# A change to a kernel

A Trainium2 kernel in raw Bass. Each change is traced through the code before it is run; then its result is given, and at the end why.

## The kernel

This version passes the check below. Parts that the changes do not touch are left out, as marked.

~~~python
import concourse.bass as bass
from concourse import mybir
from contextlib import ExitStack
P = 128
def bass_gnn_then_routed_ffn(
    nc: bass.Bass,
    x: bass.AP,
    src: bass.AP,
    dst: bass.AP,
    edge_weight: bass.AP,
    gnn_W1: bass.AP,
    gnn_b1: bass.AP,
# ... lines 13 to 21 left out
):
    f32, i32, i16 = mybir.dt.float32, mybir.dt.int32, mybir.dt.int16
    ALU, ACT, AX = mybir.AluOpType, mybir.ActivationFunctionType, mybir.AxisListType
    N, C = x.shape
    E = dst.shape[0]
    HID = ffn_W1.shape[1]
# ... lines 28 to 37 stand in the diff
    NH = NG // HALF
    NB = -(-N // P)
# ... lines 40 to 45 stand in the diff
    HA = (NB - LATE) // 2
    CLEAR = AGG * 17 // 32
    GCH = -(-NG // P)
    AHEAD = 4
    TBL = NG + AHEAD * HALF
    FULL_ROWS = E // GE
    LAST_EDGES = E - FULL_ROWS * GE
    FIRST_GATHERS = [max(1, -(-(E - (NG - 1 - u) * GE) // P)) if E < (NG - u) * GE else T for u in range(HALF)]
    FEWER = [T - n for n in FIRST_GATHERS] + [0] * HALF
    BODY = (GCH - 1) * P
    TAILG = NG - BODY
    NT = NB + NX - 1
    QB = 4
    RING = 2 * QB
    LB = 7
    PAY = HID + C
    FAR = float(NT * P)
    PG = P + NX
    PERB = 512 // PG
    FUSED = 2 * PERB
    EPS = 1e-5
    PACK = 14
    KWIN = (N - 1) // W
    LNT = 7
    LNR = LNT * P
# ... lines 71 to 81 stand in the diff
    pay_d = nc.dram_tensor("pay_scratch", [NPAD, PAY], f32, kind="Internal").ap()
    ctx = ExitStack()
    with ctx:
        def sb(name, shape, dt=f32):
            return ctx.enter_context(nc.sbuf_tensor(name, shape, dt))
        def ps(name, shape):
            return ctx.enter_context(nc.psum_tensor(name, shape, f32))
        def sem(name):
# ... lines 90 to 102 stand in the diff
        wg1 = sb("wg1", [P, KC, C])
        wg2 = sb("wg2", [P, KC, C])
        w1 = sb("w1", [P, KC, HID])
        identg = sb("identg", [P, KH, PG])
        b1col = sb("b1col", [P, KH])
        brow = sb("brow", [P, 2 * C + NX])
        zb = sb("zb", [P, C])
        ident = sb("ident", [P, P])
# ... lines 111 to 113 left out
        zeros = sb("zeros", [P, KC, P])
        stage = sb("stage", [P, KC, P])
# ... lines 116 to 118 left out
        HT = work[:, 0:HID].rearrange("p (k n) -> p k n", k=KH)
# ... lines 120 to 150 left out
        iota_p = sb("iota_p", [P, P])
        iota_w, tnum = iota_p[:, 0:W], iota_p[:, 0:NT]
# ... lines 153 to 163 left out
        def gvec(n, dt=f32):
            v = flat[:, 6 * RW + n * GCH:6 * RW + (n + 1) * GCH]
            return v if dt is f32 else v.bitcast(dt)
# ... lines 167 to 174 left out
        wdk = flat[:, 0:NX * KH * C].rearrange("p (k xc) -> p k xc", k=KH)
        o1 = NX * KH * C
        bd = flat[:, o1:o1 + NX * C]
        o2 = o1 + NX * C
# ... lines 179 to 181 left out
        lane_is = flat[:, o3:o3 + 2 * LB * P].rearrange("p (s b n) -> p s b n", s=2, b=LB)
        o4 = o3 + 2 * LB * P
        in_tile = work[:, 0:2 * LB * NT].rearrange("p (s b n) -> p s b n", s=2, b=LB)
        tile_is = flat[:, o4:o4 + 2 * LB * NT].rearrange("p (s b n) -> p s b n", s=2, b=LB)
        HTx = work[:, 0:2 * HID].rearrange("p (b k n) -> p b k n", b=2, k=KH)
        assert KC == 2 and max(o3 + QB * PAY, o4 + 2 * LB * NT) <= KC * AGG and 6 * RW + 8 * GCH <= KC * AGG
        assert 8 * GCH * P <= 16 * C and 7 * NB * NX + 16 * NB <= SLOTS * T * C
        pA = ps("pA", [P, 2, 512])
        pZ = ps("pZ", [P, 512])
        pT = ps("pT", [P, 512])
# ... lines 192 to 205 stand in the diff
        s_const = sem("constants_ready")
        NCONST = 10 + sum(n > 0 for n in FEWER)
        s_rows_clear = sem("edge_rows_padded")
        s_rows = [sem(f"edge_rows_loaded_{n}") for n in ("src", "dst", "weight")]
        s_w = sem("weights_loaded")
        s_tchain = sem("dve_table_step")
        s_float = sem("edge_rows_float")
        s_rel = sem("edge_rows_relative")
        s_tT = sem("table_transposed")
        s_tcopied = sem("table_copied")
        s_gvec = sem("group_vectors_ready")
# ... lines 217 to 233 left out
        s_aggclear = sem("aggT_cleared")
        s_blkclear = sem("aggT_block_cleared")
        s_idx = [sem(f"indices_staged_{l}") for l in range(2)]
# ... lines 237 to 242 stand in the diff
        s_ovadd = [sem(f"overflow_added_{l}") for l in range(2)]
        s_ovc = [sem(f"overflow_window_moved_{l}") for l in range(2)]
        s_stage = [sem(f"block_staged_{l}") for l in range(2)]
# ... lines 246 to 298 left out
        def need(eng, semaphore, value):
            if isinstance(value, int) and value < 1:
                return
            eng.wait_ge(semaphore, value)
        def hold(eng, semaphore, value):
            if isinstance(value, int) and value < 1:
                return
            eng.wait_ge(semaphore, value)
            if not isinstance(value, int):
                eng.sem_inc(s_held[eng.engine], 1)
        class Steps:
            def __init__(self, eng, semaphore):
                self.eng, self.sem, self.base, self.n = eng, semaphore, 0, 0
            def then(self, ins, own=False):
                self.n += 1
                ins.then_inc(self.sem, 1)
                (hold if own else need)(self.eng, self.sem, self.base + self.n)
# ... lines 316 to 340 left out
        def _(sp):
            tables = ((rsrc_i, src, s_rows[0]), (rdst_i, dst, s_rows[1]), (rwgt, edge_weight, s_rows[2]))
            def body(to, frm, done):
                sp.dma_start(to[:, 0:GCH - 1, :],
                             frm[0:BODY * GE].rearrange("(c p e) -> p c e", p=P, e=GE)).then_inc(done, 16)
            def tail(to, frm, done):
                sp.dma_start(to[0:FULL_ROWS - BODY, GCH - 1, :],
                             frm[BODY * GE:FULL_ROWS * GE].rearrange("(p e) -> p e", e=GE)).then_inc(done, 16)
                sp.dma_start(to[FULL_ROWS - BODY:FULL_ROWS - BODY + 1, GCH - 1, 0:LAST_EDGES],
                             frm[FULL_ROWS * GE:E].rearrange("(a e) -> a e", a=1)).then_inc(done, 16)
# ... lines 351 to 357 left out
            for to, frm in ((wg1, gnn_W1), (wg2, gnn_W2), (w1, ffn_W1),
                            (identg[:, :, P:PG], ffn_Wg)):
                sp.dma_start(to[:, :, :], frm.rearrange("(k p) n -> p k n", p=P)).then_inc(s_w, 16)
# ... lines 361 to 369 left out
            with sp.Fori(0, NB) as b:
                sp.wait_ge(s_elu[0], b + 3)
                sp.dma_start(h1_d[block_of(b), :], hout).then_inc(s_h1st, 16)
# ... lines 373 to 407 left out
            sp.dma_start(bd, ffn_bd.rearrange("x (a c) -> a (x c)", a=1).to_broadcast([P, NX * C])).then_inc(s_wd, 16)
# ... lines 409 to 414 left out
        def _(pool):
            pool.memset(rdst_i[0:TAILG, GCH - 1, :], N - 1).then_inc(s_rows_clear, 1)
            pool.memset(rsrc_i[0:TAILG, GCH - 1, :], 0).then_inc(s_rows_clear, 1)
            pool.memset(rwgt[0:TAILG, GCH - 1, :], 0.0).then_inc(s_rows_clear, 1)
# ... lines 419 to 427 left out
            for t in (tdst, twgt, tsrc):
                pool.memset(t[:, :, NG:TBL], 0.0).then_inc(s_tbl_clear, 1)
# ... lines 430 to 434 left out
            for u in range(HALF):
                if FEWER[u]:
                    pool.memset(rows[:, u, FIRST_GATHERS[u]:T, :], 0.0).then_inc(s_const, 1)
            def gathers(layer, source, h, quarter, first=False):
                half = quarter % 2
                for u in range(HALF):
                    s = half * HALF + u
                    if u == 0:
                        hold(pool, s_idx[layer], h + 1)
                    hold(pool, s_mm[layer], HALF * h + u + 1)
                    for t in range(FIRST_GATHERS[u] if first else T):
                        at = idx[:, quarter, u, t:t + 1]
                        pool.indirect_dma_start(rows[:, s, t, :], None, source,
                                                bass.IndirectOffsetOnAxis(at, 0))\
                            .then_inc(s_gath[layer][s], 16)
            def halves(layer, source, low, high):
                for h in range(low, high):
                    gathers(layer, source, h, h % 4)
            def rounds(layer, source, low, high):
                with pool.Fori(low // 4, high // 4) as r:
# ... lines 455 to 473 stand in the diff
                hold(pool, s_ids, t + 1)
                pool.indirect_dma_start(payx[:, q, :], None, pay_d,
                                        bass.IndirectOffsetOnAxis(ids[:, r:r + 1], 0)).then_inc(s_pg[q], 16)
# ... lines 477 to 479 left out
            def scatter(t, q, r):
                hold(pool, s_o, t + 3)
# ... lines 482 to 499 left out
        def _(act):
            def copy_table(n):
                c = n % GCH
                cnt = P if c < GCH - 1 else TAILG
# ... lines 504 to 510 stand in the diff
               .then_inc(s_aggclear, 1)
            for n in range(3 * GCH):
                copy_table(n)
            act.wait_ge(s_const, NCONST)
            act.wait_ge(s_grow, 1)
# ... lines 516 to 521 stand in the diff
                act.activation(stage[:, :, :], aggT[:, :, block_of(j)],
                               ACT.Copy).then_inc(s_stage[layer], 1)
            def exponent(layer, j):
# ... lines 525 to 529 left out
            def tick1(j, h):
# ... lines 531 to 533 left out
                if flows(0, j):
                    hold(act, s_stage[0], j + 2)
                    act.activation(aggT[:, :, block_of(j)], zeros[:, :, :], ACT.Copy).then_inc(s_blkclear, 1)
            def tick2(j, h):
# ... lines 538 to 549 left out
                act.activation(payh[:, FUSED * P:], pT[:, C:C + (KH - FUSED) * P], ACT.Copy).then_inc(s_payc, 1)
# ... lines 551 to 556 left out
            def chunk_rows(c):
                at = c * LNR - ((c + 3) >> 4) * LNSHORT - ((c + 2) >> 4) * LNR
                return bass.ds(at if isinstance(c, int) else nc.s_assert_within(
                    at, 0, N - LNR, skip_runtime_bounds_check_because="the last chunk ends at the last row"), LNR)
            def load_chunk(c, buf):
                act.dma_start(xc[buf], x[chunk_rows(c), :].rearrange("(p t) f -> p t f", t=LNT)).then_inc(s_xin, 16)
            def row_root(pair, s):
                act.wait_ge(s_var, pair + 1)
                act.activation(std[:, s:s + 2, :], mv[:, s:s + 2, :, 1], ACT.Sqrt, bias=epsc[:, :]).then_inc(s_std, 1)
            def row_normalise(pair, s):
                act.wait_ge(s_nmr, pair + 1)
                for n in range(2):
                    for t in range(T):
                        last = act.activation(rows[:, s + n, t, :], rows[:, s + n, t, :], ACT.Identity,
                                              bias=nmr[:, s + n, t:t + 1], scale=rstd[:, s + n, t:t + 1])
                    last.then_inc(s_na, 1)
# ... lines 573 to 575 left out
            def chunk_normalise(c, buf):
                act.wait_ge(s_xnmr, c + 1)
                for t in range(LNT):
                    last = act.activation(xc[buf][:, t, :], xc[buf][:, t, :], ACT.Identity,
                                          bias=xnmr[:, t:t + 1], scale=xrstd[:, t:t + 1])
                last.then_inc(s_xna, 1)
            def chunk_store(c, buf):
                hold(act, s_xna, c + 1)
                act.dma_start(xn_d[chunk_rows(c), :].rearrange("(p t) f -> p t f", t=LNT), xc[buf])\
# ... lines 585 to 609 stand in the diff
            for half in range(2):
                raw_half(RAWI - 1, half, False)
            act.wait_ge(s_xin, 16 * (LNC + 1))
            act.preload_act_table(ACT.Exp)
            for layer in range(2):
# ... lines 615 to 620 stand in the diff
                ticks(act, start, end, lambda j: (tick1, tick2)[layer](j, NH))
                if layer == 0:
                    tick1(NB, None)
            act.wait_ge(s_dlog, 1)
            act.activation(gate(1)[:, LATE:, :], gate(0)[:, LATE:, :], ACT.Exp).then_inc(s_gexp, 1)
# ... lines 626 to 630 left out
            act.activation(gate(1)[:, 0:LATE, :], gate(0)[:, 0:LATE, :], ACT.Exp).then_inc(s_gexp, 1)
            NUM = per_node(12)
            for c in range(NB // LB):
# ... lines 634 to 641 left out
            act.activation(stage[0:NB, 0, :], pG, ACT.Copy).then_inc(s_gTc, 1)
            def copy_half(t, b2):
                act.wait_ge(s_eT, t + 1)
                act.wait_ge(s_y, t + 1)
                act.activation(HTx[:, b2, 0:KH // 2, :],
                               (pB, pC)[b2][:, 0:512].rearrange("p (k n) -> p k n", k=KH // 2),
                               ACT.Copy).then_inc(s_eTa, 1)
# ... lines 649 to 653 left out
        def _(dve):
# ... lines 655 to 657 left out
            v.memset(aggT[:, 1, 0:CLEAR], 0.0).then_inc(s_aggclear, 1)
            def stage_idx(layer, h, at):
                to = idx[:, bass.ds(at, 1), :, :].rearrange("p a g t -> p (a g) t")
                v.tensor_copy(to, tsrc[:, :, bass.ds(h * HALF, HALF)].rearrange("p t g -> p g t"))\
                 .then_inc(s_idx[layer], 1)
            def tables():
                parts = ((P, slice(0, GCH - 1)), (TAILG, slice(GCH - 1, GCH)))
                dve.wait_ge(s_rows[0], 3 * 16)
                for n, c in parts:
                    v.tensor_copy(rsrc[0:n, c, :], rsrc_i[0:n, c, :]).then_inc(s_float, 1)
                dve.wait_ge(s_rows[1], 3 * 16)
# ... lines 669 to 675 stand in the diff
                dve.wait_ge(s_tcopied, GCH)
                dve.wait_ge(s_tbl_clear, 3)
                for at in range(AHEAD):
                    stage_idx(0, at, at)
                for c in range(GCH):
                    n = P if c < GCH - 1 else TAILG
                    v.tensor_scalar(rrel[0:n, c, :], rdst[0:n, c, :], LO[0:n, c:c + 1], None, ALU.subtract)\
# ... lines 683 to 697 stand in the diff
            dve.wait_ge(s_grow, 1)
            LOr, HIr, NVf, INC, STA = grow(1, i32), grow(0), grow(2), grow(3), grow(4)
            tc.then(v.tensor_copy(LOr[:, 0:NG], pROW[0]))
            tc.then(v.tensor_copy(NVf[:, 0:NG], pROW[1]))
            tc.then(v.tensor_scalar(HIr[:, 0:NG], NVf[:, 0:NG], float(W), float(W - 1), ALU.mult, ALU.add))
            tc.then(v.tensor_tensor(HIr[:, 0:NG], HIr[:, 0:NG], pROW[0], ALU.add))
            tc.then(v.tensor_scalar(HIr[:, 0:NG], HIr[:, 0:NG], float(N - 1), None, ALU.min))
            tc.then(v.tensor_tensor_scan(INC[:, 0:NG], NVf[:, 0:NG], NVf[:, 0:NG], 0.0, ALU.add, ALU.bypass))
            tc.then(v.tensor_tensor(STA[:, 0:NG], INC[:, 0:NG], NVf[:, 0:NG], ALU.subtract))
# ... lines 707 to 713 stand in the diff
            A, B, R = grow(5), grow(6), grow(7, i32)
            FL = grow(2)
            FLX = (grow(1), grow(2))
            A1 = grow(7)
            tc.then(v.memset(work[0:1, 5 * GCH * P:7 * GCH * P], -float(P)))
            tc.then(v.tensor_reduce(A[:, 0:NH], HIr[:, 0:NG].rearrange("o (h g) -> o h g", g=HALF),
                                    axis=AX.X, op=ALU.max))
            d = 1
            while d <= NH:
                tc.then(v.tensor_tensor(B[:, 0:NH + 1], A[:, 0:NH + 1], A[:, d:d + NH + 1], ALU.max))
                A, B, d = B, A, 2 * d
            tc.then(v.tensor_copy(R[:, 0:NH], A[:, 1:NH + 1]))
            tc.then(v.tensor_scalar(R[:, 0:NH], R[:, 0:NH], 7, None, ALU.arith_shift_right))
# ... lines 727 to 735 stand in the diff
            tc.then(v.tensor_tensor(FL[:, 0:NH], INC4[:, :, HALF - 1], STA4[:, :, 0], ALU.subtract))
            tc.then(v.tensor_scalar(FL[:, 0:NH], FL[:, 0:NH], 1.0, 65536.0, ALU.min, ALU.mult))
            tc.then(v.memset(FL[:, NH:NH + 1], 0.0))
            tc.then(v.tensor_copy(FLX[0][:, 0:NH + 1], FL[:, 0:NH + 1]))
            for word, ends, to in ((0, A1, 3), (1, A, 0)):
                F = FLX[word]
                tc.then(v.tensor_tensor(F[:, 1:NH + 1], F[:, 1:NH + 1], ends[:, 0:NH], ALU.add))
                tc.then(v.scalar_tensor_tensor(out=F[:, 2:NH + 1], in0=ends[:, 0:NH - 1], scalar=256.0,
                                               in1=F[:, 2:NH + 1], op0=ALU.mult, op1=ALU.add))
                tc.then(v.tensor_copy(regs[0:1, :, to], F[:, 0:NH + 1]))
# ... lines 746 to 751 stand in the diff
            dve.sem_inc(s_o, 2)
            dve.wait_ge(s_const, NCONST)
            dve.wait_ge(s_tcopied, 3 * GCH)
# ... lines 755 to 766 stand in the diff
                    with dve.Fori(ws, we) as w:
                        k = within(w - ws + 1, 1, KWIN)
                        v.tensor_scalar(cur[:, :], tdst[:, :, bass.ds(g, 1)].rearrange("p t g -> p (t g)"),
                                        woff[:, bass.ds(k, 1)], None, ALU.subtract).then_inc(s_ovc[layer], 1)
                        dve.wait_ge(s_ovc[layer], w + 1)
                        for t in range(T):
                            last = v.tensor_scalar(Sov[:, t, :], iota_w[:, :], cur[:, t:t + 1],
                                                   twgt[:, t, bass.ds(g, 1)], ALU.is_equal, ALU.mult)
                        last.then_inc(s_ovS[layer], 1)
                        dve.wait_ge(s_ovmm[layer], w + 1)
                        at = within(base + k * W, 0, N - 1)
                        far = aggT[:, :, bass.ds(at, W)]
# ... lines 779 to 809 stand in the diff
                    for t in range(T):
                        last = v.bn_stats(stats[:, s + n, t, :], rows[:, s + n, t, :])
                last.then_inc(s_st, 1)
                hold(dve, s_st, pair + 1)
                for n in range(2):
                    for t in range(T):
                        last = v.bn_aggr(mv[:, s + n, t, :], stats[:, s + n, t, :])
                last.then_inc(s_var, 1)
            def row_scales(pair, s):
                dve.wait_ge(s_std, pair + 1)
                v.reciprocal(rstd[:, s:s + 2, :], std[:, s:s + 2, :]).then_inc(s_rstd, 1)
                dve.wait_ge(s_rstd, pair + 1)
                v.scalar_tensor_tensor(out=nmr[:, s:s + 2, :], in0=mv[:, s:s + 2, :, 0], scalar=-1.0,
                                       in1=rstd[:, s:s + 2, :], op0=ALU.mult, op1=ALU.mult).then_inc(s_nmr, 1)
            def chunk_statistics(c, buf):
                dve.wait_ge(s_xin, 16 * (c + 1))
                for t in range(LNT):
                    last = v.bn_stats(xstats[:, t, :], xc[buf][:, t, :])
                last.then_inc(s_xs, 1)
                hold(dve, s_xs, c + 1)
                for t in range(LNT):
                    last = v.bn_aggr(xmv[:, t, :], xstats[:, t, :])
                last.then_inc(s_xvar, 1)
            def chunk_scales(c):
# ... lines 834 to 836 left out
                v.scalar_tensor_tensor(out=xnmr[:, :], in0=xmv[:, :, 0], scalar=-1.0, in1=xrstd[:, :],
                                       op0=ALU.mult, op1=ALU.mult).then_inc(s_xnmr, 1)
# ... lines 839 to 857 left out
            def logits_before(j):
# ... lines 859 to 862 left out
                v.tensor_tensor(lgpart[:, 1, :], pLG, brow[:, 2 * C:2 * C + NX], ALU.add).then_inc(s_lgp, 1)
                dve.wait_ge(s_lgp, j + 1)
                v.tensor_tensor(LG[:, bass.ds(j * -1 + (NB + DEPTH), 1), :].rearrange("p b e -> p (b e)"), lgpart[:, 0, :],
                                lgpart[:, 1, :], ALU.add).then_inc(s_lg, 1)
            def tick2(j, between=None):
# ... lines 868 to 873 left out
                if flows(3, j):
                    dve.wait_ge(s_xT, j + 1)
                    dve.wait_ge(s_hT, j + 1)
                    v.tensor_copy(xnT, pT[:, 0:C].rearrange("p (k n) -> p k n", k=KC)).then_inc(s_xTc, 1)
                if flows(4, j):
                    dve.wait_ge(s_hT, j + 1)
                    dve.wait_ge(s_gelu, j + 1)
                    v.tensor_tensor(hid, pB[:, :].rearrange("p (k n) -> p k n", k=KH),
                                    b1col[:, :].unsqueeze(2).to_broadcast([P, KH, P]), ALU.add).then_inc(s_hb, 1)
                if flows(1, j):
                    bc.then(elu(1, j, zb[:, :]))
                if flows(2, j):
# ... lines 886 to 888 left out
                    v.tensor_scalar(xn2, x1, bmv[:, 0:1], bstd[:, 1:2], ALU.subtract, ALU.mult).then_inc(s_xn2, 1)
                if flows(1, j):
# ... lines 891 to 893 left out
                    v.tensor_tensor(x1, zb[:, :], xb, ALU.add).then_inc(s_elu[1], 1)
# ... lines 895 to 897 left out
            for layer in range(2):
                if layer:
                    dve.wait_ge(s_blkclear, NB)
                    dve.wait_ge(s_xin, 16 * (LNC + 1))
                    dve.wait_ge(s_w, 8 * 16)
                    for s in range(SLOTS):
                        dve.wait_ge(s_gath[0][s], 16 * (T * ITERS - FEWER[s]))
                    for at in range(AHEAD):
# ... lines 906 to 918 stand in the diff
                        h = 2 * i + half
                        ahead, value = (1 - half) * HALF, (i + half + 1) * (16 * T)
# ... lines 921 to 938 stand in the diff
                with dve.Fori(0 if layer else RAWI, ITERS) as i:
                    for half in range(2):
                        h = 2 * i + half
# ... lines 942 to 953 stand in the diff
                if layer == 0:
                    tick1(NB)
# ... lines 956 to 958 left out
            PLi, TLi = (per_node(n).bitcast(i32) for n in (13, 14))
            EARLY, LAST_ONES, ALL = slice(LATE, NB), slice(0, LATE), slice(0, NB)
            def wide(a, b):
                return a[:, b].unsqueeze(2).to_broadcast([P, b.stop - b.start, NX])
            def across(a, b):
                return a.unsqueeze(1).to_broadcast([P, b.stop - b.start, NX])
# ... lines 965 to 975 left out
            def valid_choice(b):
                v.tensor_tensor(OHg[:, b, :], SCg[:, b, :], wide(VAL, b), ALU.mult).then_inc(s_oh, 1)
# ... lines 978 to 988 left out
            dve.wait_ge(s_mm[1], NG + SLOTS)
# ... lines 990 to 1050 left out
            for c in range(NB // LB):
# ... lines 1052 to 1056 left out
                v.tensor_tensor(in_tile[:, n, :, :], tnum[:, :].unsqueeze(1).to_broadcast([P, LB, NT]),
                                blocks(TIL, NT), ALU.is_equal).then_inc(s_in, 1)
                v.tensor_tensor(lane_is[:, n, :, :], iota_p[:, :].unsqueeze(1).to_broadcast([P, LB, P]),
                                blocks(LAN, P), ALU.is_equal).then_inc(s_lane, 1)
                if c == 1:
                    gate_sums(LAST_ONES)
                    v.tensor_tensor(GATEg, EMg, RSg, ALU.mult).then_inc(s_gfin, 1)
            dve.wait_ge(s_lmm, NB // LB)
            et = Steps(dve, s_et)
            et.then(v.tensor_scalar(lists[:, :], pL, float(N), None, ALU.add))
            def stage_ids(t, r):
                v.tensor_copy(ids[:, r:r + 1], lists[:, bass.ds(t, 1)]).then_inc(s_ids, 1)
# ... lines 1069 to 1076 left out
            v.tensor_scalar(etab[0:1, :], ex, float(C), None, ALU.mult).then_inc(s_etr, 1)
            dve.wait_ge(s_wd, 16 * (KH + 1))
            dve.wait_ge(s_etr, 1)
            def copy_half(t, b2):
                dve.wait_ge(s_eT, t + 1)
                v.tensor_copy(HTx[:, b2, KH // 2:KH, :],
                              (pB, pC)[b2][:, 512:1024].rearrange("p (k n) -> p k n", k=KH // 2)).then_inc(s_eTd, 1)
            def output(t, q, nth):
                ec = dve.value_load(etab[0:1, bass.ds(t, 1)], min_val=0, max_val=(NX - 1) * C)
                dve.wait_ge(s_y, t + 3)
                v.tensor_tensor(obuf[:, q, :], pA[:, q % 2, 0:C], bd[:, bass.ds(ec, C)], ALU.add).then_inc(s_yb, 1)
                dve.wait_ge(s_gg[q], 16 * nth)
                dve.wait_ge(s_yb, t + 1)
                v.scalar_tensor_tensor(out=obuf[:, q, :], in0=obuf[:, q, :], scalar=gates[:, q:q + 1],
                                       in1=payx[:, q, HID:PAY], op0=ALU.mult, op1=ALU.add).then_inc(s_o, 1)
# ... lines 1092 to 1103 left out
        def _(pe):
            mm = nc.tensor.matmul
            for layer in range(2):
                pe.sem_inc(s_mm[layer], SLOTS)
            pe.wait_ge(s_const, 4)
            def transposed(n, rowtable, c):
# ... lines 1110 to 1117 stand in the diff
            for c in range(GCH):
                transposed(c, rsrc, c)
            pe.wait_ge(s_rows[2], 3 * 16)
# ... lines 1121 to 1125 left out
            pe.wait_ge(s_gvec, 1)
            for c in range(GCH):
                cnt = P if c < GCH - 1 else TAILG
                at = NG - c * P - cnt
                for to, vector in zip(pROW, (gvec(0), gvec(3))):
                    last = mm(to[:, at:at + cnt], vector[0:cnt, c:c + 1], flip[0:cnt, P - cnt:P],
                              start=True, stop=True)
            last.then_inc(s_grow, 1)
            pe.wait_ge(s_tcopied, 3 * GCH)
            pe.wait_ge(s_regs, 1)
            pe.wait_ge(s_const, NCONST)
# ... lines 1137 to 1142 stand in the diff
                        last = mm(to[:, k * W:(k + 1) * W], rows[:, slot, t, k * P:(k + 1) * P], Sx[:, t, :],
                                  start=(t == 0), stop=(t == T - 1))
                last.then_inc(semaphore, 1)
            def z_part(layer, j):
# ... lines 1147 to 1149 left out
                for k in range(KC):
                    last = mm(pZ[:, 0:C], stage[:, k, :], wg[:, k, :], start=(k == 0), stop=(k == KC - 1))
# ... lines 1152 to 1154 left out
            def tick2(j):
# ... lines 1156 to 1163 left out
                for m in range(FUSED, KH):
                    at = C + (m - FUSED) * P
# ... lines 1166 to 1187 left out
            def rows_ready(layer, i, h, u, half, raw):
                if raw:
                    pe.wait_ge(s_na, HALF * h + u + 1)
                else:
                    pe.wait_ge(s_gath[layer][half * HALF + u], (i + 1) * (16 * T) - 16 * FEWER[half * HALF + u])
            def half_of(layer, i, half, raw, tick):
                h = 2 * i + half
                ovf, start, end = half_flags(pe, layer, h)
                with pe.If(ovf > 0):
                    for u in range(HALF):
                        ws, we = overflow_windows(pe, HALF * h + u)
                        with pe.If(ws < we):
                            with pe.Fori(ws, we) as w:
                                rows_ready(layer, i, h, u, half, raw)
                                pe.wait_ge(s_ovS[layer], w + 1)
                                products(half * HALF + u, Sov, pOV, s_ovmm[layer])
                            pe.wait_ge(s_ovadd[layer], we)
                for u in range(HALF):
# ... lines 1206 to 1216 stand in the diff
                    half_of(0, i, half, True, None)
            pe.wait_ge(s_na, HALF * (2 * RAWI + 1))
            for layer, tick in ((0, tick1), (1, tick2)):
                with pe.Fori(0 if layer else RAWI, ITERS) as i:
                    for half in range(2):
                        half_of(layer, i, half, False, tick)
                _, start, end = half_flags(pe, layer, NH)
                ticks(pe, start, end, tick)
            def early(what, n):
                b = slice(LATE + n * HA, LATE + (n + 1) * HA)
                return mm(pA[:, n, 0:HA * NX], what[:, :], gate(3)[:, b, :].rearrange("p b e -> p (b e)"),
                          start=True, stop=True)
            def late(to, what):
                return mm(to[:, 0:LATE * NX], what[:, :], gate(3)[:, 0:LATE, :].rearrange("p b e -> p (b e)"),
# ... lines 1231 to 1246 left out
            late(pC, ones).then_inc(s_rank, 1)
# ... lines 1248 to 1259 left out
            nc.tensor.transpose(pG, per_node(4), ident[:, :]).then_inc(s_gT, 1)
            pe.wait_ge(s_wd, 16 * (KH + 1))
# ... lines 1262 to 1301 left out
~~~

## The check

Each version is built for the chip and then run in the instruction-level simulator with its race detector on. The run must end, and the outputs must be finite and agree with the reference within bounds. A version can fail by a data race, a semaphore race, a deadlock, NaN or inf, wrong values, a read of memory that it has not written, or a refusal by the build. The simulator fills memory that was never written with NaN and refuses most reads of bytes that still belong to an earlier tile.

## Change 1, to the kernel above

~~~diff
--- before.py
+++ after.py
@@ -28,10 +28,10 @@
     NX = ffn_Wg.shape[1]
     KC = C // P
     KH = HID // P
-    T = 4
+    T = 7
     GE = T * P
-    W = 96
-    SLOTS = 8
+    W = P
+    SLOTS = 4
     HALF = SLOTS // 2
     ITERS = -(-E // (GE * SLOTS))
     NG = ITERS * SLOTS
@@ -40,6 +40,7 @@
     LAST = N - (NB - 1) * P
     NPAD = NB * P
     LEAD = 3
+    PACE = 0.875
     DEPTH = 5
     AGG = NPAD + W
     LATE = DEPTH + 1
@@ -71,11 +72,11 @@
     LNC = NB // LNT
     RAWI = LNC // 2 + 1
     LNSHORT = LNC * LNR - N
-    assert NH - 1 + LEAD >= NB and LATE + 2 * HA == NB
-    assert SLOTS == 2 * HALF and HALF == 4 and NB < 256 and NPAD < (1 << PACK)
-    assert NB % (2 * LB) == 0 and C + (KH - FUSED) * P <= 512 and 0 < TAILG <= 32 and FULL_ROWS > BODY
+    assert int(PACE * (NH - 1)) + LEAD >= NB and NH <= P and LATE + 2 * HA == NB
+    assert SLOTS == 2 * HALF and HALF == 2 and T * P <= 1024 and NB < 256 and NPAD < (1 << PACK)
+    assert NB % (2 * LB) == 0 and C + (KH - FUSED) * P <= 512 and 0 < TAILG <= P and FULL_ROWS > BODY
     assert NB == LNC * LNT and LNC == 2 * (RAWI - 1) and RAWI % 2 == 0 and LNC == 14 and NT % RING == 1 and NH < P
-    assert ITERS % 2 == 1 and ITERS > RAWI + 2 and RAWI % 4 == 0 and E > (NG - SLOTS) * GE
+    assert NH % 4 == 0 and ITERS > RAWI + 3 and RAWI % 4 == 0 and E > (NG - SLOTS) * GE
     xn_d = nc.dram_tensor("xn_scratch", [N, C], f32, kind="Internal").ap()
     h1_d = nc.dram_tensor("h1_scratch", [NPAD, C], f32, kind="Internal").ap()
     gate_d = nc.dram_tensor("gate_scratch", [NB, P], f32, kind="Internal").ap()
@@ -90,13 +91,15 @@
             return ctx.enter_context(nc.semaphore(name))
         aggT = sb("aggT", [P, KC, AGG])
         rows = sb("rows", [P, SLOTS, T, C])
-        tdst = sb("tdst", [P, T, TBL])
-        twgt = sb("twgt", [P, T, TBL])
+        tab = sb("tab", [P, 2, T, TBL])
+        tdst, twgt = tab[:, 0, :, :], tab[:, 1, :, :]
+        tnext = sb("tnext", [P, 2, 2, T, HALF])
         tsrc = sb("tsrc", [P, T, TBL], i16)
         idx = sb("idx", [P, AHEAD, HALF, T], i32)
         S = sb("S", [P, HALF, T, W])
         Sov = sb("Sov", [P, T, W])
         cur = sb("cur", [P, T])
+        gsum = sb("gsum", [P, HALF * C])
         woff = sb("woff", [P, KWIN + 1])
         regs = sb("regs", [1, NH + 1, 4], i32)
         wins = sb("wins", [1, NG, 2], i32)
@@ -192,14 +195,14 @@
         pB = ps("pB", [P, 1024])
         pC = ps("pC", [P, 1024])
         pOV = pZ[:, C:C + KC * W]
-        pROW = (pC[0:1, 0:NG], pT[0:1, 0:NG])
+        pROW = (pA[0:1, 0, 0:NG], pT[0:1, 0:NG])
         pL = pT[:, 0:NT]
         pG = pZ[0:NB, 0:P]
         pF = pC[:, :].rearrange("p (b n) -> p b n", b=2)[:, :, 0:PERB * PG].rearrange("p b (c g) -> p b c g", g=PG)
-        pLG = pZ[:, C + KC * W:C + KC * W + NX]
-        def group_sum(u):
-            at = u % 2 * C
-            return pA[:, u // 2, at:at + KC * W]
+        pLG = pC[:, 512 - NX:512]
+        pG2 = pA[:, 0, :]
+        pSUM = pA[:, 1, :]
+        assert PERB * PG + NX <= 512 and HALF * C <= 512 and KC * W == C and 2 * C <= 512
         block = ctx.enter_context(nc.Block())
         s_held = {e.engine: sem(f"held_{n}") for n, e in
                   (("sync", nc.sync), ("pool", nc.gpsimd), ("dve", nc.vector), ("act", nc.scalar))}
@@ -237,6 +240,9 @@
         s_gath = [[sem(f"rows_gathered_{l}_{i}") for i in range(SLOTS)] for l in range(2)]
         s_S = [sem(f"S_ready_{l}") for l in range(2)]
         s_mm = [sem(f"group_multiplied_{l}") for l in range(2)]
+        s_gc = [sem(f"group_sums_copied_{l}") for l in range(2)]
+        s_tr = [sem(f"group_sums_transposed_{l}") for l in range(2)]
+        s_tab = [sem(f"table_columns_copied_{l}") for l in range(2)]
         s_add = [sem(f"group_added_{l}") for l in range(2)]
         s_ovS = [sem(f"overflow_S_ready_{l}") for l in range(2)]
         s_ovmm = [sem(f"overflow_multiplied_{l}") for l in range(2)]
@@ -455,19 +461,19 @@
                     for n in range(4):
                         gathers(layer, source, 4 * r + (low % 4 + n), (low + n) % 4)
             RAWH = 2 * RAWI + 1
-            LOOPS = (RAWH - 2) // 4 * 4 + 2
+            LOOPS = RAWH // 4 * 4
             pool.wait_ge(s_tcopied, 3 * GCH)
             gathers(0, x, 0, 0, first=True)
-            halves(0, x, 1, 2)
-            rounds(0, x, 2, LOOPS)
+            halves(0, x, 1, 4)
+            rounds(0, x, 4, LOOPS)
             halves(0, x, LOOPS, RAWH)
             pool.wait_ge(s_xst, 16 * LNC + 1)
-            halves(0, xn_d, RAWH, RAWH + 1)
-            rounds(0, xn_d, RAWH + 1, NH)
+            halves(0, xn_d, RAWH, LOOPS + 4)
+            rounds(0, xn_d, LOOPS + 4, NH)
             pool.wait_ge(s_h1st, 16 * NB)
             gathers(1, h1_d, 0, 0, first=True)
-            halves(1, h1_d, 1, 2)
-            rounds(1, h1_d, 2, NH)
+            halves(1, h1_d, 1, 4)
+            rounds(1, h1_d, 4, NH)
             pool.wait_ge(s_payst, 16 * NB)
             pool.wait_ge(s_x1st, 16 * NB)
             def gather(t, q, r):
@@ -504,7 +510,7 @@
                 act.wait_ge(s_tT, n + 1)
                 at = NG - c * P - cnt
                 act.activation((tsrc, twgt, tdst)[n // GCH][:, :, at:at + cnt],
-                               pB[:, (n % 2) * 512:(n % 2 + 1) * 512].rearrange("p (t g) -> p t g", t=T)[:, :, 0:cnt],
+                               (pB, pC)[n % 2][:, 0:T * P].rearrange("p (t g) -> p t g", t=T)[:, :, 0:cnt],
                                ACT.Copy).then_inc(s_tcopied, 1)
             act.wait_ge(s_const, 2)
             act.activation(aggT[:, 1, CLEAR:], zeros[:, 0, 0:1].to_broadcast([P, AGG - CLEAR]), ACT.Copy)\
@@ -516,6 +522,9 @@
             act.wait_ge(s_tcopied, 3 * GCH)
             act.activation(aggT[:, 0, :], zeros[:, 0, 0:1].to_broadcast([P, AGG]), ACT.Copy).then_inc(s_aggclear, 1)
             act.wait_ge(s_regs, 1)
+            def copy_sums(layer, h):
+                act.wait_ge(s_mm[layer], HALF * h + HALF + SLOTS)
+                act.activation(gsum[:, :], pG2, ACT.Copy).then_inc(s_gc[layer], 1)
             def stage_block(layer, j, h):
                 act.wait_ge(s_add[layer], HALF * h + HALF)
                 hold(act, s_z[layer], j + 1)
@@ -585,25 +594,22 @@
                    .then_inc(s_xst, 16)
             load_chunk(0, 0)
             act.sem_inc(s_xst, 1)
-            for pair in range(HALF // 2):
-                row_root(pair, 2 * pair)
+            row_root(0, 0)
             row_normalise(0, 0)
             chunk_root(0)
-            row_normalise(1, 2)
             def raw_half(i, half, with_chunk):
                 h = 2 * i + half
                 ahead = (1 - half) * HALF
                 if with_chunk:
                     hold(act, s_xst, 16 * h + 1)
                     load_chunk(h + 1, 1 - half)
-                row_root(2 * h + 2, ahead)
-                row_normalise(2 * h + 2, ahead)
+                row_root(h + 1, ahead)
+                row_normalise(h + 1, ahead)
+                copy_sums(0, h)
                 if with_chunk:
                     chunk_normalise(h, half)
                     chunk_store(h, half)
                     chunk_root(h + 1)
-                row_root(2 * h + 3, ahead + 2)
-                row_normalise(2 * h + 3, ahead + 2)
             with act.Fori(0, LNC // 2) as i:
                 for half in range(2):
                     raw_half(i, half, True)
@@ -615,6 +621,7 @@
                 with act.Fori(0 if layer else RAWI, ITERS) as i:
                     for half in range(2):
                         h = 2 * i + half
+                        copy_sums(layer, h)
                         _, start, end = half_flags(act, layer, h)
                         ticks(act, start, end, lambda j: (tick1, tick2)[layer](j, h))
                 _, start, end = half_flags(act, layer, NH)
@@ -669,7 +676,7 @@
                 for n, c in parts:
                     tc.then(v.tensor_copy(rdst[0:n, c, :], rdst_i[0:n, c, :]))
                 LO, HI, D, Q = gvec(0), gvec(1), gvec(2), gvec(3)
-                Di, Qi, NVi = gvec(5, i32), gvec(6, i32), gvec(7, i32)
+                Di, Qi = gvec(5, i32), gvec(6, i32)
                 tc.then(v.memset(flat[:, 6 * RW:6 * RW + 2 * GCH], 0.0))
                 for n, c in parts:
                     tc.then(v.tensor_reduce(LO[0:n, c], rdst[0:n, c, :], axis=AX.X, op=ALU.min))
@@ -683,15 +690,11 @@
                      .then_inc(s_rel, 1)
                 for n, c in parts:
                     tc.then(v.tensor_reduce(HI[0:n, c], rdst[0:n, c, :], axis=AX.X, op=ALU.max))
-                assert W == 96
+                assert W == 128
                 tc.then(v.tensor_tensor(D, HI, LO, ALU.subtract))
                 tc.then(v.tensor_copy(Di, D))
-                tc.then(v.tensor_scalar(Qi, Di, 5, None, ALU.arith_shift_right))
-                tc.then(v.tensor_copy(Q, Qi))
-                tc.then(v.tensor_scalar(D, Q, 21846.0, None, ALU.mult))
-                tc.then(v.tensor_copy(Di, D))
-                tc.then(v.tensor_scalar(NVi, Di, 16, None, ALU.arith_shift_right))
-                v.tensor_copy(Q, NVi).then_inc(s_gvec, 1)
+                tc.then(v.tensor_scalar(Qi, Di, 7, None, ALU.arith_shift_right))
+                v.tensor_copy(Q, Qi).then_inc(s_gvec, 1)
             tables()
             dve.wait_ge(s_const, 4)
             v.tensor_copy(identg[:, :, 0:P], ident[:, :].unsqueeze(1).to_broadcast([P, KH, P])).then_inc(s_const, 1)
@@ -707,7 +710,7 @@
             for r, frm in ((0, STA), (1, INC)):
                 tc.then(v.tensor_copy(wins[0:1, :, r], frm[:, 0:NG]))
             LO4 = LOr[:, 0:NG].rearrange("o (h g) -> o h g", g=HALF)
-            for r in range(2):
+            for r in range(HALF // 2):
                 pair = regs[0:1, 0:NH, 1 + r]
                 tc.then(v.tensor_scalar(pair, LO4[:, :, 2 * r + 1], PACK, None, ALU.logical_shift_left))
                 tc.then(v.tensor_tensor(pair, pair, LO4[:, :, 2 * r], ALU.bitwise_or))
@@ -727,9 +730,11 @@
             tc.then(v.tensor_copy(A[:, 0:NH], R[:, 0:NH]))
             tc.then(v.tensor_scalar(A[:, 0:NH], A[:, 0:NH], -1.0, float(NB - 1), ALU.mult, ALU.add))
             dve.wait_ge(s_const, NCONST)
-            tc.then(v.tensor_scalar(B[:, 0:NH], tnum[0:1, 0:NH], float(LEAD), None, ALU.add))
+            tc.then(v.tensor_scalar(B[:, 0:NH], iota_p[0:1, 0:NH], PACE, float(LEAD), ALU.mult, ALU.add))
+            tc.then(v.tensor_copy(R[:, 0:NH], B[:, 0:NH]))
+            tc.then(v.tensor_copy(B[:, 0:NH], R[:, 0:NH]))
             tc.then(v.tensor_tensor(A[:, 0:NH], A[:, 0:NH], B[:, 0:NH], ALU.min))
-            tc.then(v.tensor_scalar(A1[:, 0:NH], tnum[0:1, 0:NH], 2.0, -4.0 * (RAWI - 1), ALU.mult, ALU.add))
+            tc.then(v.tensor_scalar(A1[:, 0:NH], iota_p[0:1, 0:NH], 2.0, -4.0 * (RAWI - 1), ALU.mult, ALU.add))
             tc.then(v.scalar_tensor_tensor(out=A1[:, 0:NH], in0=A1[:, 0:NH], scalar=0.0, in1=A[:, 0:NH],
                                            op0=ALU.max, op1=ALU.min))
             INC4, STA4 = (a[:, 0:NG].rearrange("o (h g) -> o h g", g=HALF) for a in (INC, STA))
@@ -746,6 +751,7 @@
             tc.then(v.memset(work[:, LNT * C:2 * HID + C], 0.0))
             tc.then(v.memset(pZ[:, :], 0.0))
             tc.then(v.memset(pT[:, 0:C], 0.0))
+            tc.then(v.memset(pB[:, T * P:1024], 0.0))
             v.memset(bmv[:, :], 1.0).then_inc(s_regs, 1)
             for sm in (s_zb[0], s_zb[1], s_xn2, s_hb, s_elu[0], s_elu[1], s_var2, s_xTc, s_lg):
                 dve.sem_inc(sm, 1)
@@ -755,12 +761,16 @@
             dve.wait_ge(s_tbl_clear, 3)
             dve.wait_ge(s_regs, 1)
             dve.wait_ge(s_aggclear, 3)
-            def build_S(layer, g, half):
-                dve.wait_ge(s_mm[layer], g + (SLOTS - HALF + 1))
-                for t in range(T):
-                    last = v.tensor_scalar(S[:, half, t, :], iota_w[:, :], tdst[:, t, bass.ds(g, 1)],
-                                           twgt[:, t, bass.ds(g, 1)], ALU.is_equal, ALU.mult)
-                last.then_inc(s_S[layer], 1)
+            def copy_columns(layer, h, buf):
+                v.tensor_copy(tnext[:, buf, :, :, :], tab[:, :, :, bass.ds(h * HALF, HALF)]).then_inc(s_tab[layer], 1)
+            def build_S(layer, h, buf):
+                dve.wait_ge(s_tab[layer], h + 1)
+                for u in range(HALF):
+                    dve.wait_ge(s_mm[layer], HALF * h + u + (SLOTS - HALF + 1))
+                    for t in range(T):
+                        last = v.tensor_scalar(S[:, u, t, :], iota_w[:, :], tnext[:, buf, 0, t, u:u + 1],
+                                               tnext[:, buf, 1, t, u:u + 1], ALU.is_equal, ALU.mult)
+                    last.then_inc(s_S[layer], 1)
             def overflow(layer, g, base):
                 ws, we = overflow_windows(dve, g)
                 with dve.If(ws < we):
@@ -779,31 +789,25 @@
                         v.tensor_tensor(far, far, pOV.rearrange("p (k n) -> p k n", k=KC), ALU.add)\
                          .then_inc(s_ovadd[layer], 1)
                         hold(dve, s_ovadd[layer], w + 1)
-            def bases_of(h, u):
-                pair = dve.value_load(regs[0:1, bass.ds(h, 1), 1 + u // 2], min_val=0,
+            def bases_of(h):
+                pair = dve.value_load(regs[0:1, bass.ds(h, 1), 1], min_val=0,
                                       max_val=(1 << 2 * PACK) - 1)
                 return [nc.s_assert_within(one, 0, N - 1, skip_runtime_bounds_check_because=
                                            "a dst is below the number of nodes")
                         for one in (pair & ((1 << PACK) - 1), pair >> PACK)]
             def wide_groups(layer, h):
                 hold(dve, s_add[layer], HALF * h + HALF)
-                for u in range(0, HALF, 2):
-                    bases = bases_of(h, u)
-                    for n in range(2):
-                        overflow(layer, HALF * h + u + n, bases[n])
-            def pair_ready(layer, h, u):
-                bases = bases_of(h, u)
-                dve.wait_ge(s_mm[layer], HALF * h + u + 2 + SLOTS)
-                return bases
-            def add_group(layer, h, u, base):
-                g = HALF * h + u
-                hold(dve, s_add[layer], g + HALF)
-                to = aggT[:, :, bass.ds(base, W)]
-                v.tensor_tensor(to, to, group_sum(u).rearrange("p (k n) -> p k n", k=KC), ALU.add)\
-                 .then_inc(s_add[layer], 1)
-            def next_matrices(layer, h, u):
-                for n in range(2):
-                    build_S(layer, HALF * h + HALF + u + n, u + n)
+                bases = bases_of(h)
+                for u in range(HALF):
+                    overflow(layer, HALF * h + u, bases[u])
+            def add_groups(layer, h):
+                bases = bases_of(h)
+                dve.wait_ge(s_tr[layer], h + 1)
+                for u in range(HALF):
+                    hold(dve, s_add[layer], HALF * h + u + HALF)
+                    to = aggT[:, :, bass.ds(bases[u], W)]
+                    v.tensor_tensor(to, to, pSUM[:, u * C:(u + 1) * C].rearrange("p (k n) -> p k n", k=KC), ALU.add)\
+                     .then_inc(s_add[layer], 1)
             def row_statistics(pair, s, value):
                 for n in range(2):
                     dve.wait_ge(s_gath[0][s + n], value - 16 * FEWER[s + n])
@@ -906,13 +910,12 @@
                         stage_idx(layer, at, at)
                     tc.then(v.memset(pC[:, :], 0.0))
                 dve.sem_inc(s_add[layer], HALF)
-                for u in range(HALF):
-                    build_S(layer, u, u)
+                for buf in range(2):
+                    copy_columns(layer, buf, buf)
+                build_S(layer, 0, 0)
                 if layer == 0:
-                    for pair in range(HALF // 2):
-                        row_statistics(pair, 2 * pair, 16 * T)
-                    for pair in range(HALF // 2):
-                        row_scales(pair, 2 * pair)
+                    row_statistics(0, 0, 16 * T)
+                    row_scales(0, 0)
                     chunk_statistics(0, 0)
                     chunk_scales(0)
                     def raw_half(i, half, with_chunk):
@@ -921,18 +924,15 @@
                         ovf, _, _ = half_flags(dve, 0, h)
                         with dve.If(ovf > 0):
                             wide_groups(0, h)
-                        for u in range(0, HALF, 2):
-                            pair = 2 * h + 2 + u // 2
-                            row_statistics(pair, ahead + u, value)
-                            bases = pair_ready(0, h, u)
-                            add_group(0, h, u, bases[0])
-                            row_scales(pair, ahead + u)
-                            add_group(0, h, u + 1, bases[1])
-                            next_matrices(0, h, u)
-                            if with_chunk and u == 0:
-                                chunk_statistics(h + 1, 1 - half)
+                        row_statistics(h + 1, ahead, value)
+                        row_scales(h + 1, ahead)
+                        build_S(0, h + 1, 1 - half)
+                        if with_chunk:
+                            chunk_statistics(h + 1, 1 - half)
+                        add_groups(0, h)
                         if with_chunk:
                             chunk_scales(h + 1)
+                        copy_columns(0, h + 2, half)
                         stage_idx(0, h + AHEAD, (i & 1) * 2 + half)
                     for h in range(2 * RAWI):
                         raw_half(h // 2, h % 2, h < LNC)
@@ -942,12 +942,10 @@
                         ovf, start, end = half_flags(dve, layer, h)
                         with dve.If(ovf > 0):
                             wide_groups(layer, h)
+                        build_S(layer, h + 1, 1 - half)
                         ticks(dve, start, end, (tick1, tick2)[layer])
-                        for u in range(0, HALF, 2):
-                            bases = pair_ready(layer, h, u)
-                            for n in range(2):
-                                add_group(layer, h, u + n, bases[n])
-                            next_matrices(layer, h, u)
+                        add_groups(layer, h)
+                        copy_columns(layer, h + 2, half)
                         stage_idx(layer, h + AHEAD, (i & 1) * 2 + half)
                 _, start, end = half_flags(dve, layer, NH)
                 ticks(dve, start, end, (tick1, tick2)[layer])
@@ -1110,8 +1108,7 @@
                 cnt = P if c < GCH - 1 else TAILG
                 need(pe, s_tcopied, n - 1)
                 for t in range(T):
-                    at = (n % 2) * 512 + t * P
-                    last = nc.tensor.transpose(pB[:, at:at + cnt], rowtable[0:cnt, c, t * P:(t + 1) * P],
+                    last = nc.tensor.transpose((pB, pC)[n % 2][:, t * P:t * P + cnt], rowtable[0:cnt, c, t * P:(t + 1) * P],
                                                flip[0:cnt, P - cnt:P])
                 last.then_inc(s_tT, 1)
             pe.wait_ge(s_float, 2)
@@ -1137,6 +1134,19 @@
             for sm in (s_xT, s_hT, s_z[0], s_z[1], s_log, s_hback):
                 pe.sem_inc(sm, 1)
             pe.sem_inc(s_y, 2)
+            def group_products(slot, u):
+                for t in range(T):
+                    last = mm(pG2[:, u * C:(u + 1) * C], S[:, u, t, :], rows[:, slot, t, :],
+                              start=(t == 0), stop=(t == T - 1))
+                return last
+            def transpose_sums(layer, h):
+                pe.wait_ge(s_gc[layer], h + 1)
+                pe.wait_ge(s_add[layer], HALF * h + HALF)
+                for u in range(HALF):
+                    for k in range(KC):
+                        at = u * C + k * P
+                        last = nc.tensor.transpose(pSUM[:, at:at + P], gsum[:, at:at + P], ident[:, :])
+                last.then_inc(s_tr[layer], 1)
             def products(slot, Sx, to, semaphore):
                 for k in range(KC):
                     for t in range(T):
@@ -1206,11 +1216,10 @@
                     g = HALF * h + u
                     rows_ready(layer, i, h, u, half, raw)
                     pe.wait_ge(s_S[layer], g + 1)
-                    if u % 2 == 0:
-                        pe.wait_ge(s_add[layer], g + 2)
-                    products(half * HALF + u, S[:, u, :, :], group_sum(u), s_mm[layer])
+                    group_products(half * HALF + u, u).then_inc(s_mm[layer], 1)
                 if not raw:
                     ticks(pe, start, end, tick)
+                transpose_sums(layer, h)
             pe.wait_ge(s_w, 8 * 16)
             with pe.Fori(0, RAWI) as i:
                 for half in range(2):
~~~

### Trace

1. The diff, in order.
- T 4→7, W 96→128, SLOTS 8→4, so HALF=2. PACE and new asserts are added.
- `tab` joins tdst and twgt. `tnext` and `gsum` are new.
- pROW moves to pA bank 0 and pT. pLG moves to pC columns up to 512. pG2 is pA bank 0, pSUM is pA bank 1.
- Semaphores s_gc, s_tr, s_tab are added. The Pool gather ranges change.
- Table transposes alternate pB/pC. ACT gains `copy_sums`, and its raw half handles one pair.
- DVE: shift by 7, one base column, paced B, memset of pB[:, 896:1024], column-copied `build_S`, `add_groups`.
- PE: `group_products` and `transpose_sums`. The s_add wait before products goes.

2. Sizes. The asserts give C=256, KH=8, NB=98 and NT=98+NX-1 with NT%8==1, so NX=8 fits. E is not printed; 200000 fits both versions: old ITERS=49, NG=392; new ITERS=56, NG=224, NH=112. Then 112%4=0, int(0.875*111)+3=100≥98, 200000>220*896=197120, GCH=2, TAILG=96, FULL_ROWS=223, LAST_EDGES=192. The overlay assert gives 7*98*8+16*98=7056≤4*7*256=7168. pLG: 3*136+8=416≤512.

3. SBUF. rows -4096 B, S +1024, Sov +2048, gsum +2048, tables about -80, tnext +224, idx -32, aggT +256, regs +224, wins -1344, woff about -132. The growth is under 200 bytes, so no total is needed.

4. First gathers. u=0: ceil((200000-199808)/128)=2; u=1: 223*896<200000, so T. FEWER=[5,0,0,0] has SLOTS entries. The Pool clears rows[:,0,2:7,:] and NCONST=11 counts one such memset.

5. Tables. Transpose t writes columns t*128, so none crosses a bank. `need(pe, s_tcopied, n - 1)` frees buffer n%2 once copy n-2 is done. K=96 with flip[0:96, 32:128] is a consistent reversal. flat needs 6*1792+16=10768 (taking RW as GCH*T*P), which stays inside aggT[:,0,:] (12672), the plane cleared last.

6. Row arithmetic. grow rows are 256 wide. d runs 1..64, reaching 64+113=177. R and A1 share grow(7), but R is consumed by `tensor_copy(B, R)` before A1 is written. B is rounded to an integer before packing, and either rounding leaves the last end at 98. Column 2 of regs stays unwritten, and the rewritten `bases_of` reads column 1 only. HIr uses W, so a window's full extent still bounds finished blocks.

7. Is the pB memset ordered? DVE writes pB columns 896:1024, in the bank holding 512:1024. ACT copies n=0,2,4 read pB[:,0:896]. After `dve.wait_ge(s_grow, 1)` all PE transposes are complete, since PE matmuls finish in order. Transpose 5 waited only for copy 3, so copy 4 is not tied to DVE: `dve.wait_ge(s_tcopied, 3 * GCH)` comes after the memset, and printed ACT lines never increment s_const. The bytes are disjoint, so no value is at risk. The bank is shared, and by the Trainium skill's PSUM page simultaneous access collides. In time, copy 4 starts before s_grow is possible (transpose 5 needs only copy 3, but both follow rrel), and DVE then runs about forty chained instructions ahead of the memset. Overlap is therefore very unlikely; an ordering-only bank rule would flag it. This remains open as a risk.

8. Gathers. h=0; 1..3; rounds 4..15; 16; then xn_d 17..19 and rounds 20..111. Quarter = h%4 throughout. Slot reuse: group g waits s_mm≥g+1, which with the initial 4 means g-4 was multiplied. Staging h+4 follows `add_groups(h)`, so gathers of h have landed. The last read is tsrc columns 230:232 of TBL=232.

9. S and tnext. s_tab starts at 2. Half 0 builds h=1 from buffer 1 needing 2, then copies columns of 2 into buffer 0, making 3. Half 1 needs 3. S[u] of group g waits s_mm≥g+3, so g-2 is done. At h=111 the build of 112 reads zero columns from 224 on, cleared by Pool, and PE never uses it. Layer 1's rebuild follows it in DVE order.

10. Removed wait `pe.wait_ge(s_add[layer], g + 2)`: what guards pG2 now? PE writes pG2 for h after `transpose_sums(h-1)`, which waited s_gc≥h, hence ACT's copy. gsum is overwritten only after s_mm≥2h+6, which follows the transposes of h-1 in PE completion order. pSUM: s_add≥2h+2 means the adds of h-1 are complete. h=0: 2≥2; h=111: 224 of 224. Readers wait s_tr≥h+1.

11. Accumulation. u=1's start clears has_written in pG2's bank after u=0 is finished, data kept. S.T@rows is [128 nodes, 256 channels]; transposing two 128-blocks gives the channel-major form that aggT needs. The two adds are chained by hold.

12. Cycles? Raw half h: ACT normalises h+1, then copies sums of h. PE multiplies h with s_na and s_S from the half before. DVE's `build_S(h+1)` waits for those products, then chunk statistics, then s_tr. ACT `chunk_root(h+1)` needs statistics issued before `add_groups`. s_na ends at 34=2*17. Non-raw: each engine passes products, then ticks, then sums, and of the adds stage_block needs only those of h-1. No cycle.

13. Row statistics: value (i+half+1)*112 on slots `ahead`, ahead+1. h=0 waits for first fills of slots 2,3; h=1 for second fills of 0,1 with 80 subtracted on slot 0. Pair indices h+1 match on ACT and DVE.

14. pLG now shares pC's first bank with pF. The PE lines of tick2 and part of logits_before are left out, so flags and waits there cannot be judged. `tc.then(v.memset(pC...))` covers its first read.

15. Weighing. Every new buffer has a closing wait. The riskiest new access for values is pG2 reuse, closed by `pe.wait_ge(s_gc[layer], h + 1)`. The one open item is the pB memset sharing a bank with copy 4's read: disjoint bytes, far apart in time, unordered by a semaphore. The unseen pLG order adds some doubt. The forecast leans to a pass, with a bank race as the main alternative.

Verdict before the run: it passes the check (chance of passing: 60 in 100).

### Result

The version failed with a data race.

~~~text
PsumBankConflict: PSUM bank conflict (core 0): DVE WRITE(pB) and the earlier Activation READ(pB) both use PSUM bank 5, partitions 0-31, and nothing orders them: the earlier instruction is Activation instruction #6 and engine DVE is only synchronized with Activation instructions through #5.
Prior Instruction I-1802 : ACT Activation wait:S[table_transposed]>=5 out=[dt.float32@tab_set+96:[[3248, 128], [232, 7], [1, 128]]] in=[dt.float32@pB_set:[[1024, 128], [1, 896]], 0, 1, 0] func=ActivationFunctionType.Copy  update:S[table_copied]++1
Current Instruction I-2765 : DVE Memset wait:S[dve_table_step]>=54 out=[dt.float32@pB_set+896:[[1024, 128], [1, 128]]] mode=Const constant=0  update:S[dve_table_step]++1
~~~

## Trying a fix

Step 7 found this fault: I-2765 is its added pB memset, I-1802 is copy 4 (wait table_transposed>=5), Activation #6, while DVE is ordered only through #5, copy 3. A repair must put `s_tcopied` before the memset, still ahead of `s_regs`.

~~~diff
--- before.py
+++ after.py
@@ -752,4 +752,5 @@
             tc.then(v.memset(pZ[:, :], 0.0))
             tc.then(v.memset(pT[:, 0:C], 0.0))
+            dve.wait_ge(s_tcopied, 3 * GCH)
             tc.then(v.memset(pB[:, T * P:1024], 0.0))
             v.memset(bmv[:, :], 1.0).then_inc(s_regs, 1)
~~~

With GCH=2 the wait asks for all six table copies, so copy 4 has finished before DVE writes bank 5. No cycle arises: the copies need only PE transposes, which precede `s_grow`, and no printed line there waits for `s_regs`. The later equal wait stays and is harmless. What remains is a second fault hidden so far, chiefly `pLG` sharing a bank with `pF` in left-out lines, so a pass is likely but not sure. Chance of passing: 74 in 100.

The patched version failed with a data race.

~~~text
PsumBankConflict: PSUM bank conflict (core 0): Activation READ(pC) and the earlier PE WRITE(pC) both use PSUM bank 6, partitions 0-31, and nothing orders them: the earlier instruction is PE instruction #2300 and engine Activation is only synchronized with PE instructions through #2298. Two engines may not access one 2048-byte PSUM bank within the same 32-partition quadrant at the same time, reads included and whether or not their bytes overlap (here partitions 0-127 on PE and 0-127 on Activation): the bank is one single-ported RAM per partition and the hardware does not arbitrate. On trn2 the NEFF runs to completion and NRT reports TRAINIUM_NC_ERROR_TYPE_PSUM_COLLISION (NRT_EXEC_COMPLETED_WITH_ERR, code 1004), a colliding read can return corrupted data and a colliding Activation or DVE write is mostly dropped; measured for every pairing of a PE write, an Activation read or write and a DVE read or write in one block, clean across quadrants and across banks. Order the two with a semaphore wait, or put them on different banks. (neuron-cc's scheduler fences such pairs, in a pass concours
~~~

### A second try, on top of the first

The first fault is gone, and another that it hid now shows. The message is cut at its end. Activation reads pC in bank 6 after PE write #2300, while it is ordered only through PE #2298. `pLG = pC[:, 512 - NX:512]` put the logits in the bank where `pF` begins. Likely #2300 is a logit matmul in tick2's left-out lines, issued after those the read waits for. Step 14 left this order unjudged. The kernel before the change kept `pLG` in pZ, but W=128 makes `pOV` fill pZ up to column 512. A repair must take the logits out of pC. `pOV` can move to pSUM's bank: DVE signals `s_ovS` only after `wide_groups` held for the adds of h-1, and PE passes `s_ovadd` before `transpose_sums`. That frees pZ for `pLG`, without touching left-out waits.

~~~diff
--- before.py
+++ after.py
@@ -195,10 +195,10 @@
         pB = ps("pB", [P, 1024])
         pC = ps("pC", [P, 1024])
-        pOV = pZ[:, C:C + KC * W]
+        pOV = pA[:, 1, 0:KC * W]
         pROW = (pA[0:1, 0, 0:NG], pT[0:1, 0:NG])
         pL = pT[:, 0:NT]
         pG = pZ[0:NB, 0:P]
         pF = pC[:, :].rearrange("p (b n) -> p b n", b=2)[:, :, 0:PERB * PG].rearrange("p b (c g) -> p b c g", g=PG)
-        pLG = pC[:, 512 - NX:512]
+        pLG = pZ[:, C:C + NX]
         pG2 = pA[:, 0, :]
         pSUM = pA[:, 1, :]
~~~

`pLG` returns to the bank it shared with z in the version that passed, and pC holds no `pLG` write for Activation's read to meet. `pOV` takes columns 0:256 of pA bank 1, between the adds of h-1 and the transposes of h; ACT's `pG2` copy stays in bank 0. The setup memset still covers all of pZ. The main risk is a further hidden fault in the ticks or the tail, or left-out lines that count on the changed places. Chance of passing: 72 in 100.

The patched version passed the check.

The run confirms that both reported conflicts are gone; the patched version was not run on a chip. The two edits of this try were not tested apart. The patch cures: `s_tcopied` orders the memset, and `pLG` leaves pC. It gives up pC as the place of `pLG` and pZ as the place of `pOV`. The first try's "the copies need only PE transposes" is false: `act.wait_ge(s_const, 2)` also precedes them. Each try's "A repair must" is too strict: any order by a semaphore, or a different bank, meets the rule. That #2300 is a logit matmul is a guess at left-out lines.

## Why change 1 failed

The rule is the check's own, and the Trainium skill's page "PSUM — Partial Sum Buffer" likewise guards by bank × quadrant: two engines on one bank and the same 32-partition quadrant need an order between them, even for disjoint bytes. A producer's wait for an older copy gives none for the newer ones. Before the change no printed setup line cleared pB.

The second fault falls under the same rule. Placing a result in the free columns of another result's bank brings the engines that use either result under that rule, whichever access comes first. Before the change `pLG` stood in pZ, outside pC's banks, and W=96 left room for it behind `pOV`.

On a chip, overlap would raise `PSUM_COLLISION`, but DVE runs dozens of chained steps after s_grow, so actual overlap looks unlikely. That is not run, and harm stays unclear.

The trace in hindsight. Step 7 found the exact pair of the first fault, then called overlap "very unlikely" and wrote that "an ordering-only bank rule would flag it". Step 15 still forecast a pass. The unchecked assumption was that the race detector judges by time; it judges by order, bank conflicts included.

Step 7's clause that copy 4 "starts before s_grow is possible" has no line behind it, since transpose 5 needs only copy 3 and no printed wait before the memset covers copy 4.

Step 7's "so no value is at risk" is also false: the skill's PSUM page says that a read that collides in one bank and quadrant mostly returns wrong data, even at disjoint columns. Step 15's "The one open item" is false too: the pLG order that step 14 left unjudged was open as well.

Step 14 saw that pLG shares pC's first bank with pF and rightly said that the left-out waits could not be judged. The second run reported a conflict in that bank, and the patched version, with pLG in pZ, passed. Step 15 gave this only "some doubt"; moving a result into a bank that another engine reads deserved more weight. The SBUF items of step 3 whose declarations are printed recount correctly. Step 12's "each engine passes products, then ticks, then sums" is false for ACT, whose `copy_sums(layer, h)` stands before its `ticks`; neither failure came from that.

To carry over. When a change adds an engine's access, read or write, to a PSUM bank that another engine accesses in the same 32-partition quadrant, or moves a result into such a bank, find the waits that order each such pair, even for disjoint columns, or use a different bank. A long gap in time is not an order, and a producer's wait on copy n-2 does not cover the later copies.
